# A change to a kernel

A Trainium2 kernel in raw Bass. Each change is traced through the code before it is run; then its result is given, and at the end why.

## The inputs

From the reference program:

~~~python
kernel_name = 'mk_conv_attn_hybrid_d2_conv_nhwc256_r4_e3a4cd'
~~~

The reference program's inputs, by name, type and shape:

~~~text
x: float32 [8, 56, 56, 64]
L0_conv_W1: float32 [32, 64, 4]
L0_conv_B1: float32 [32, 4]
L0_conv_G1: float32 [32, 4]
L0_conv_Be1: float32 [32, 4]
L0_conv_M1: float32 [32, 4]
L0_conv_V1: float32 [32, 4]
L0_conv_W2: float32 [32, 3, 3, 4, 4]
L0_conv_B2: float32 [32, 4]
L0_conv_G2: float32 [32, 4]
L0_conv_Be2: float32 [32, 4]
L0_conv_M2: float32 [32, 4]
L0_conv_V2: float32 [32, 4]
L0_conv_W3: float32 [32, 4, 64]
L0_conv_B3: float32 [32, 64]
L0_conv_G3: float32 [32, 64]
L0_conv_Be3: float32 [32, 64]
L0_conv_M3: float32 [32, 64]
L0_conv_V3: float32 [32, 64]
L1_attn_W_qkv: float32 [192, 64]
L1_attn_W_proj: float32 [64, 64]
L1_attn_b_proj: float32 [64]
L1_attn_temperature: float32 [1]
L1_ffn_W_gat: float32 [64, 16]
L1_ffn_att_src: float32 [4, 4]
L1_ffn_att_dst: float32 [4, 4]
L1_ffn_b_gat: float32 [16]
L1_ffn_ln_gamma: float32 [16]
L1_ffn_ln_beta: float32 [16]
L1_ffn_W1: float32 [4, 64, 128]
L1_ffn_b1: float32 [4, 128]
L1_ffn_W2: float32 [4, 128, 64]
L1_ffn_b2: float32 [4, 64]
L1_ffn_edge_index: int32 [2, 262144]
~~~

## The kernel

This version passes the check below. Parts that the changes do not touch are left out, as marked.

~~~python
from contextlib import ExitStack
import numpy as np
import concourse.bass as bass
from concourse import mybir
F32 = mybir.dt.float32
BF16 = mybir.dt.bfloat16
I32 = mybir.dt.int32
ALU = mybir.AluOpType
ACT = mybir.ActivationFunctionType
AX = mybir.AxisListType
N, H, W, C = 8, 56, 56, 64
PATHS, DP = 32, 4
CHUNKS = PATHS * C // 128
ROWS = 8
TILES = H // ROWS
PIX = ROWS * W
SUB = 4
TOK = PIX // SUB
TOKENS = N * H * W
BN_EPS, LN_EPS = 1e-3, 1e-5
HEADS, HD = 8, 8
HALO = 3
QROWS = QCOLS = 4
QB = QROWS * QCOLS
WIN = QROWS + 2 * HALO
KEYS = WIN * WIN
STRIPS = H // QROWS
BLOCKS = W // QCOLS
SPIX = QROWS * W
FEATURES = QROWS + 16
KROWS = C + FEATURES
PH, PW = H + 2 * HALO, W + 2 * HALO
def ahead(n, t, k):
    return n + (t + k) // TILES, (t + k) % TILES
def wait(eng, semaphore, value):
    if not isinstance(value, int) or value > 0:
        eng.wait_ge(semaphore, value)
class Link:
    def __init__(self, eng, semaphore):
        self.eng, self.semaphore, self.n = eng, semaphore, 0
    def __call__(self, instruction):
        self.n += 1
        instruction.then_inc(self.semaphore, 1)
        self.eng.wait_ge(self.semaphore, self.n)
class Strip:
    def __init__(self, turn, par):
        self.turn, self.par, self.i = turn, par, turn * 2 + par
    def step(self, k):
        return Strip(self.turn + (self.par + k) // 2, (self.par + k) % 2)
def mask_features():
    far = -float(2 ** 100)
    keys = np.zeros((STRIPS, FEATURES, WIN, PW), np.float32)
    for s in range(STRIPS):
        for ky in range(WIN):
            row = QROWS * s + ky - HALO
            for j in range(QROWS):
                if abs(ky - HALO - j) > HALO or not 0 <= row < H:
                    keys[s, j, ky, :] = far
    for x in range(PW):
        near = {c % 16 for c in range(W) if abs(c - (x - HALO)) <= HALO} if 0 <= x - HALO < W else set()
        for j in range(16):
            if j not in near:
# ... lines 63 to 71 stand in the diff
LOW = EF // 128
SRC_BITS = 15
def partition_signs():
    bits = (np.arange(128)[:, None] >> np.arange(8)) & 1
    cols = [bits[:, 0]] + [bits[:, j - 1] ^ bits[:, j] for j in range(1, 7)] + [bits[:, 6]]
    return (1 - 2 * np.stack(cols, axis=1)).astype(np.float32)
EXPERTS, GHEADS = 4, 4
GH = GHEADS * EXPERTS
# ... lines 80 to 82 left out
JC = 7
# ... lines 84 to 86 left out
FC = 128
NFC = EF // FC
HOT = 8
AHEAD = 4
STATE = 2 * GHEADS + GH
# ... lines 92 to 104 left out
class Sort:
# ... lines 106 to 128 left out
    def vector_steps(self, dve, bank):
        now, steps, turns = 0, 0, 0
        out = []
        def one(kind, args, now, steps, turns, half):
            if half == 0:
                wait(dve, self.stepped, steps)
                wait(dve, self.turn_done, turns * self.ROUNDS)
# ... lines 136 to 149 left out
        def copy_back(now, turns, r):
            dve.wait_ge(self.turn_ready, turns * self.ROUNDS + r + 1)
            size = LOW // self.ROUNDS
            dve.tensor_copy(self.buffers[1 - now][:].rearrange("h (p l) -> h l p", l=LOW)[:, r * size:(r + 1) * size, :],
                            bank[:].rearrange("h (l p) -> h l p", p=128)).then_inc(self.turn_done, 1)
# ... lines 155 to 168 left out
        slot, at = 0, {}
# ... lines 170 to 173 left out
    def turn(self, pe, bank, ident, now, steps, turns, r):
        pe.wait_ge(self.stepped, steps)
        wait(pe, self.turn_done, turns * self.ROUNDS + r)
# ... lines 177 to 181 left out
def conv_phase(nc, io, t1_dram, q_dram, kpad_dram, vpad_dram, sorted_dram):
    with ExitStack() as ctx:
        sb = lambda name, shape, dt=F32: ctx.enter_context(nc.sbuf_tensor(name, shape, dt))
        ps = lambda name, shape: ctx.enter_context(nc.psum_tensor(name, shape, F32))
        semaphores = []
        def sem(name):
            semaphores.append(ctx.enter_context(nc.semaphore(name)))
            return semaphores[-1]
        ident = sb("c_ident", [128, 128])
# ... lines 191 to 196 left out
        pair = sb("c_pair", [128, 2])
# ... lines 198 to 222 left out
        t1 = sb("t1", [TOK, TILES, SUB, C])
# ... lines 224 to 249 left out
        const_in = sem("const_in")
# ... lines 251 to 265 left out
        t1_view = t1_dram.rearrange("(n t s p) c -> n t p s c", n=N, t=TILES, s=SUB)
        xc_view = io["x_ch"].rearrange("c n (t q) -> n t c q", t=TILES)
        N_CONST = 13
# ... lines 269 to 277 left out
        with nc.Block() as block:
            @block.sync
            def _(sp):
                loads = [(ident[:], io["ident"]), (pathmask[:], io["pathmask"]), (fold[:], io["fold"]),
# ... lines 282 to 289 left out
                for dst, src in loads:
                    sp.dma_start(dst, src).then_inc(const_in, 16)
# ... lines 292 to 318 left out
                def image(n, last):
                    for t in range(TILES):
                        if not last:
                            sp.wait_ge(u_done, n * TILES + t + 1)
                            load_x(n + 1, t)
                        stores(n, t)
# ... lines 325 to 338 left out
            def _(pe):
# ... lines 340 to 405 left out
                def image(n, first, last):
                    for t in range(TILES):
                        if not (last and t + 3 >= TILES):
                            reduce_1x1(*ahead(n, t, 3))
                        others = {}
                        if not (first and t == 0):
                            others[FOLD_AT] = lambda at=ahead(n, t, -1): to_tokens(*at)
                        if not (first and t <= 1):
                            others[TURN_AT] = lambda at=ahead(n, t, -2): z_to_channels(*at)
                            others[PROJECT_AT] = lambda at=ahead(n, t, -2): project(*at)
                        expand(n, t, [] if last and t + 2 >= TILES else conv3(*ahead(n, t, 2)), others)
# ... lines 417 to 429 left out
            def _(act):
# ... lines 431 to 441 left out
                def h1_relu(n, t):
                    g = n * TILES + t
                    act.wait_ge(a1_ready, g + 1)
                    act.activation(h1[:, ROWS * t + 1:ROWS * (t + 1) + 1, 1:W + 1],
                                   psH1[:, 0:PIX].rearrange("p (y x) -> p y x", x=W),
                                   ACT.Relu, bias=s1[:, 1:2], scale=s1[:, 0:1]).then_inc(h1_done, 1)
                def h2_relu(n, t):
                    act.wait_ge(c_ready, n * TILES + t + 1)
                    act.activation(h2[:, SLOT[t]], psH2[:, 0:PIX], ACT.Relu, bias=s2[:, 1:2], scale=s2[:, 0:1]).then_inc(h2_done, 1)
# ... lines 451 to 464 left out
                def relu(n, t, first):
# ... lines 466 to 468 left out
                    act.activation(t1[:, t], usum[:], ACT.Relu).then_inc(t1_done, 1)
# ... lines 470 to 476 left out
                def qkv(n, t, first):
# ... lines 478 to 488 left out
                    act.activation(v[:, t], psV[0:TOK, 0:SUB * C].rearrange("p (s c) -> p s c", c=C), ACT.Copy).then_inc(v_done, 1)
                def image(n, first, last):
                    for t in range(TILES):
                        if not (last and t + 3 >= TILES):
                            h1_relu(*ahead(n, t, 3))
                        if not (last and t + 1 >= TILES):
                            second_part(*ahead(n, t, 1))
                            store_parts(*ahead(n, t, 1))
                        if not (first and t == 0):
                            relu(*ahead(n, t, -1), first)
                        if not (first and t <= 1):
                            turned(*ahead(n, t, -2))
                        if not (last and t + 1 >= TILES):
                            stack_parts(*ahead(n, t, 1))
                        if not (first and t <= 1):
                            qkv(*ahead(n, t, -2), first)
                        if not (last and t + 2 >= TILES):
                            h2_relu(*ahead(n, t, 2))
                        if not (first and t == 0):
                            layernorm(*ahead(n, t, -1))
# ... lines 509 to 526 left out
            def _(dve):
                dve.wait_ge(const_in, 16 * N_CONST)
# ... lines 529 to 563 left out
                dve.tensor_tensor(w3p[:, 2, :].rearrange("p (a c) -> p a c", a=2), w3r[:], w3p[:, 1, :].rearrange("p (a c) -> p a c", a=2), ALU.subtract).then_inc(weights, 1)
                base = link.n
                LN_STEPS = 6
                def layernorm_ops(n, t):
# ... lines 568 to 575 left out
                    def total():
                        dve.wait_ge(t1_done, g + 1)
                        dve.tensor_reduce(st(0), t1[:, t], AX.X, ALU.add).then_inc(ln_step, 1)
# ... lines 579 to 581 left out
                    def center():
                        dve.wait_ge(ln_step, at(2))
                        dve.tensor_tensor(cen[:], t1[:, t], bc(1), ALU.add).then_inc(ln_step, 1)
                    def square():
                        dve.wait_ge(ln_step, at(3))
                        dve.tensor_tensor(sq[:], cen[:], cen[:], ALU.mult).then_inc(ln_step, 1)
                    def squares():
                        dve.wait_ge(ln_step, at(4))
                        dve.tensor_reduce(st(2), sq[:], AX.X, ALU.add).then_inc(ln_step, 1)
# ... lines 591 to 593 left out
                    def inverse():
                        dve.wait_ge(std_done, g + 1)
                        dve.reciprocal(st(5), st(4)).then_inc(ln_step, 1)
                    def scale():
# ... lines 598 to 610 left out
                def rest(n, t):
                    g = n * TILES + t
                    dve.wait_ge(part_done[0], g + 1)
                    wait(dve, split_done, g)
                    dve.tensor_tensor(h2r[:], h2[:, SLOT[t]], h2p[:, SLOT[t], 0], ALU.subtract).then_inc(rest_done, 1)
                def last_part(n, t):
                    g = n * TILES + t
                    dve.wait_ge(part_done[1], g + 1)
                    dve.tensor_tensor(h2p[:, SLOT[t], 2], h2r[:], h2p[:, SLOT[t], 1], ALU.subtract).then_inc(split_done, 1)
                def tile(n, t, pending):
                    g = n * TILES + t
                    for c in range(CHUNKS):
                        for k, at in enumerate(SORT_SLOTS):
                            if at == c and g * len(SORT_SLOTS) + k in sort_at:
                                sort_at.pop(g * len(SORT_SLOTS) + k)()
                        if g + 1 < N * TILES:
# ... lines 627 to 645 left out
                for n in range(N):
                    for t in range(TILES):
                        tile(n, t, [] if n == 0 and t == 0 else layernorm_ops(*ahead(n, t, -1)))
                for op in layernorm_ops(N - 1, TILES - 1):
# ... lines 650 to 652 left out
        clear(nc, semaphores)
def attention_phase(nc, io, t1_dram, q_dram, kpad_dram, vpad_dram, t2_dram):
    with ExitStack() as ctx:
        sb = lambda name, shape, dt=F32: ctx.enter_context(nc.sbuf_tensor(name, shape, dt))
        sb2 = lambda name, shape: [sb(f"{name}{i}", shape) for i in range(2)]
        ps = lambda name, shape: ctx.enter_context(nc.psum_tensor(name, shape, F32))
        semaphores = []
# ... lines 660 to 748 stand in the diff
                    pool.wait_ge(kq_loaded[par], 48 * (st.turn + 1))
# ... lines 750 to 776 stand in the diff
                def scores(st):
                    i, par = st.i, st.par
# ... lines 779 to 785 stand in the diff
                                          q_exp[par][:, blk].rearrange("k h m -> k (h m)"),
                                          keys[par][:].rearrange("k (y x) -> k y x", x=PW)[:, :, x:x + WIN],
                                          start=True, stop=True)
# ... lines 789 to 796 stand in the diff
                                             prob[par][:, blk * KEYS:(blk + 1) * KEYS], ident[:])
                        m.then_inc(pt_ready, 1)
# ... lines 799 to 902 stand in the diff
    with ExitStack() as ctx:
        sb = lambda name, shape, dt=F32: ctx.enter_context(nc.sbuf_tensor(name, shape, dt))
        sem = lambda name: ctx.enter_context(nc.semaphore(name))
        key = sb("i_key", [128, EF], I32)
        dst = sb("i_dst", [128, EF], I32)
        part_i = sb("i_part", [128, EF], I32)
        dstf = sb("i_dstf", [128, EF])
        out = sb("i_out", [128, NFC, 6, FC])
        first = sb("i_first", [128, 1], I32)
        ends = sb("i_ends", [128, 2])
        const_in = sem("const_in"); step = sem("step"); digits = sem("digits"); limits = sem("limits"); stored = sem("stored")
        chunks = lambda a: a[:].rearrange("p (k f) -> p k f", f=FC)
        with nc.Block() as block:
            @block.sync
            def _(sp):
                sp.dma_start(key[:].bitcast(F32), key_dram).then_inc(const_in, 16)
                sp.wait_ge(digits, 1)
                sp.dma_start(digit_dram.rearrange("k p d f -> p k d f"), out[:, :, 4:6, :]).then_inc(stored, 16)
                sp.dma_start(first_dram, first[:]).then_inc(stored, 16)
# ... lines 922 to 926 left out
            def _(dve):
                done = Link(dve, step)
                dve.wait_ge(const_in, 16)
# ... lines 930 to 934 left out
                dve.tensor_copy(first[:], dst[:, 0:1])
# ... lines 936 to 946 left out
def table_phase(nc, io, t2_dram, z_dram, table_dram, adst_dram):
    with ExitStack() as ctx:
        sb = lambda name, shape, dt=F32: ctx.enter_context(nc.sbuf_tensor(name, shape, dt))
        sb2 = lambda name, shape: [sb(f"{name}{i}", shape) for i in range(2)]
        ps = lambda name, shape: ctx.enter_context(nc.psum_tensor(name, shape, F32))
        sem = lambda name: ctx.enter_context(nc.semaphore(name))
        ident = sb("t_ident", [128, 128])
# ... lines 954 to 956 left out
        t2 = sb2("t_t2", [128, JC, C])
        cen = sb2("t_cen", [128, JC, C])
        sq = sb2("t_sq", [128, JC, C])
        z = sb2("t_z", [128, JC, C])
        stat = sb2("t_stat", [128, 6, JC])
# ... lines 962 to 968 left out
        const_in = sem("const_in"); weights = sem("weights")
        loaded = [sem(f"loaded{i}") for i in range(2)]
        stored = [sem(f"stored{i}") for i in range(2)]
        step = sem("step"); cen_done = sem("cen_done"); sq_done = sem("sq_done"); var_done = sem("var_done")
        std_done = sem("std_done"); inv_done = sem("inv_done"); z_done = sem("z_done")
        zt_ready = sem("zt_ready"); zt_done = sem("zt_done"); row_ready = sem("row_ready"); row_done = sem("row_done")
        t2_view = t2_dram.rearrange("(p k j) c -> k p j c", p=128, j=JC)
# ... lines 976 to 978 left out
        PARTS = [(0, 4), (4, JC)]
# ... lines 980 to 983 left out
        with nc.Block() as block:
            @block.sync
            def _(sp):
                sp.dma_start(ident[:], io["ident"]).then_inc(const_in, 16)
                sp.dma_start(wg[:, 0:GH], io["wgat"]).then_inc(const_in, 16)
                for k, name in enumerate(("att_src", "att_dst")):
                    sp.dma_start(att[:, k, :], io[name].rearrange("(a h) e -> a (h e)", a=1).to_broadcast([C, GH])).then_inc(const_in, 16)
                sp.dma_start(t2[0][:], t2_view[0]).then_inc(loaded[0], 16)
                sp.dma_start(t2[1][:], t2_view[1]).then_inc(loaded[1], 16)
# ... lines 993 to 999 left out
                with sp.Fori(0, NCH // 2 - 1) as turn:
                    for par in range(2):
                        sp.wait_ge(cen_done, turn * 2 + par + 1)
                        sp.dma_start(t2[par][:], t2_view[turn * 2 + par + 2]).then_inc(loaded[par], 16)
# ... lines 1004 to 1009 left out
            def _(dve):
                dve.wait_ge(const_in, 64)
# ... lines 1012 to 1019 left out
                def layernorm(turn, par):
# ... lines 1021 to 1023 left out
                    dve.tensor_reduce(st(0), t2[par][:], AX.X, ALU.add).then_inc(step, 1)
# ... lines 1025 to 1030 left out
                    dve.tensor_reduce(st(2), sq[par][:], AX.X, ALU.add).then_inc(step, 1)
# ... lines 1032 to 1034 left out
                    dve.reciprocal(st(5), st(4)).then_inc(inv_done, 1)
                every_chunk(dve, layernorm)
            @block.gpsimd
            def _(pool):
                def squares_and_scale(turn, par):
# ... lines 1040 to 1042 left out
                    pool.wait_ge(inv_done, k + 1)
# ... lines 1044 to 1079 left out
def edge_phase(nc, io, z_dram, table_dram, adst_dram, digit_dram, edge_dram, node_dram, first_dram, b_dram, state_dram, y_dram):
    with ExitStack() as ctx:
        sb = lambda name, shape, dt=F32: ctx.enter_context(nc.sbuf_tensor(name, shape, dt))
        sb2 = lambda name, shape, dt=F32: [sb(f"{name}{i}", shape, dt) for i in range(2)]
        sem = lambda name: ctx.enter_context(nc.semaphore(name))
# ... lines 1085 to 1098 left out
        row = [sb(f"e_row{i}", [128, FC, ROW]) for i in range(AHEAD)]
# ... lines 1100 to 1103 left out
        part = sb("e_part", [128, FC, GH])
# ... lines 1105 to 1113 left out
        const_in = sem("const_in"); weights_in = sem("weights_in"); zeroed = sem("zeroed"); b_zeroed = sem("b_zeroed"); b_placed = sem("b_placed")
# ... lines 1115 to 1120 left out
        GROUPS = FC // HOT
        b_filled = sem("b_filled"); summed = sem("summed"); leaked = sem("leaked"); maxed = sem("maxed")
# ... lines 1123 to 1132 left out
        with nc.Block() as block:
# ... lines 1134 to 1202 left out
            def _(dve):
# ... lines 1204 to 1239 left out
                def scans(turn, s):
# ... lines 1241 to 1243 left out
                    st, last = state[par], state[1 - par][:, FC - 1, :]
# ... lines 1245 to 1348 left out
def join_phase(nc, io, state_dram, node_dram, first_dram, ends_dram, sums_dram):
    with ExitStack() as ctx:
        sb = lambda name, shape, dt=F32: ctx.enter_context(nc.sbuf_tensor("j_" + name, shape, dt))
        sem = lambda name: ctx.enter_context(nc.semaphore(name))
        ident = sb("ident", [128, 128]); last_pos = sb("last_pos", [128, 1])
# ... lines 1354 to 1366 left out
        sums = sb("sums", [128, 128, STATE])
# ... lines 1368 to 1370 left out
        const_in = sem("const_in"); ix_in = sem("ix_in"); widened = sem("widened"); turned = sem("turned"); step = sem("step")
# ... lines 1372 to 1376 left out
        with nc.Block() as block:
# ... lines 1378 to 1408 left out
            def _(dve):
# ... lines 1410 to 1420 left out
                dve.tensor_copy(wide[:, 3:5, :], ends[:].unsqueeze(2).to_broadcast([128, 2, GH])).then_inc(widened, 1)
# ... lines 1422 to 1455 left out
                dve.tensor_tensor(fdrop[:, 1, :], head_of(0), fixed[:, 0:GHEADS], ALU.subtract).then_inc(fix_limited, 1)
# ... lines 1457 to 1463 left out
            def _(pe):
                pe.wait_ge(const_in, 64)
# ... lines 1466 to 1474 left out
            def _(act):
                act.wait_ge(limited, 1)
                act.activation(weight[:], drop[:], ACT.Exp).then_inc(exped, 1)
                act.wait_ge(fix_limited, 1)
                act.activation(fw[:], fdrop[:], ACT.Exp).then_inc(fix_exped, 1)
def output_phase(nc, io, table_dram, adst_dram, sums_dram, y_dram, t2_dram, out_dram):
    with ExitStack() as ctx:
        sb = lambda name, shape, dt=F32: ctx.enter_context(nc.sbuf_tensor("g_" + name, shape, dt))
        sem = lambda name: ctx.enter_context(nc.semaphore(name))
        SLOTS, NCH = 4, JT // JC
        row = sb("row", [128, JT, ROW]); adst = sb("adst", [128, JT, GHEADS]); sums = sb("sums", [128, JT, STATE])
        consts = sb("consts", [128, 3, GH])
# ... lines 1487 to 1493 left out
        t2 = [sb(f"t2_{i}", [128, JC, C]) for i in range(SLOTS)]
# ... lines 1495 to 1503 left out
        t2_view = t2_dram.rearrange("(p k j) c -> k p j c", p=128, j=JC)
# ... lines 1505 to 1510 left out
        def scale(eng, turn, s):
            k = turn * SLOTS + s
            return eng.tensor_tensor(scaled[s % 2][:].rearrange("p j e c -> p (j e) c"), y[s][:].rearrange("p j e c -> p (j e) c"),
                                     gate[:].rearrange("p j e -> p (j e)")[:, bass.ds(k * (JC * EXPERTS), JC * EXPERTS)]
                                     .unsqueeze(2).to_broadcast([128, JC * EXPERTS, C]), ALU.mult).then_inc(scale_done[s % 2], 1)
        with nc.Block() as block:
            @block.sync
            def _(sp):
                sp.dma_start(row[:], by_token(table_dram)).then_inc(rows_in, 16)
                sp.dma_start(adst[:], by_token(adst_dram)).then_inc(rows_in, 16)
                sp.dma_start(sums[:], by_token(sums_dram)).then_inc(rows_in, 16)
                for k, name in enumerate(("b_gat", "ln_gamma", "ln_beta")):
                    sp.dma_start(consts[:, k, :], io[name].rearrange("(a h) -> a h", a=1).to_broadcast([128, GH])).then_inc(rows_in, 16)
                def load(turn, s):
                    sp.dma_start(y[s][:].rearrange("p j e c -> p j (e c)"), y_view[turn * SLOTS + s]).then_inc(y_in[s], 16)
                    sp.dma_start(t2[s][:], t2_view[turn * SLOTS + s]).then_inc(y_in[s], 16)
# ... lines 1527 to 1540 left out
            def _(dve):
# ... lines 1542 to 1547 left out
                dve.tensor_tensor(drop[:, 1], top[:], score[:], ALU.subtract).then_inc(dropped, 1)
# ... lines 1549 to 1578 left out
                dve.tensor_tensor(rel[:], best[:], along(high[:], EXPERTS), ALU.subtract).then_inc(related, 1)
# ... lines 1580 to 1583 left out
                done(dve.reciprocal(high[:], high[:]))
                dve.tensor_tensor(gate[:], gate[:], along(high[:], EXPERTS), ALU.mult).then_inc(gated, 1)
                dve.wait_ge(gated, 1)
                with dve.Fori(0, NCH // SLOTS) as turn:
                    for s in range(SLOTS):
                        use = turn * (SLOTS // 2) + s // 2
                        if s % 2 == 0:
                            dve.wait_ge(y_in[s], (turn + 1) * 32)
                            dve.wait_ge(mixed, turn * SLOTS + s)
                            scale(dve, turn, s)
                        dve.wait_ge(scale_done[s % 2], use + 1)
                        dve.wait_ge(res_ready[s % 2], use)
                        dve.tensor_reduce(mix[s % 2][:], scaled[s % 2][:].rearrange("p j e c -> p j c e"), AX.X, ALU.add)\
                           .then_inc(mixed, 1)
            @block.gpsimd
            def _(pool):
                pool.wait_ge(gated, 1)
                def add(turn, s):
# ... lines 1602 to 1604 left out
                    pool.tensor_tensor(res[s][:], mix[s % 2][:], t2[s][:], ALU.add).then_inc(res_ready[s % 2], 1)
                with pool.Fori(0, NCH // SLOTS) as turn:
                    for s in range(0, SLOTS, 2):
# ... lines 1608 to 1610 left out
                        scale(pool, turn, s + 1)
# ... lines 1612 to 1614 left out
            def _(act):
                act.wait_ge(dropped, 1)
                act.activation(weight[:], drop[:], ACT.Exp).then_inc(weighed, 1)
# ... lines 1618 to 1620 left out
                act.activation(gate[:], rel[:], ACT.Exp).then_inc(exped, 1)
def host_layout(inputs):
# ... lines 1623 to 1627 left out
    out = {
        "x": f(x),
        "x_ch": f(x.reshape(N, H * W, C).transpose(2, 0, 1)),
# ... lines 1631 to 1634 left out
        "bn3": f(np.stack([conv(k + "3").reshape(CHUNKS, 128).T for k in ("B", "G", "Be", "M", "V")], axis=1)),
        "bn3e": f(np.stack([np.repeat(conv(k + "3"), DP, axis=0) for k in ("G", "V")], axis=1)),
        "wqkv": f(g("L1_attn_W_qkv").T),
        "temperature": f(g("L1_attn_temperature")),
        "ident": np.eye(128, dtype=np.float32),
        "pathmask": np.kron(np.eye(PATHS), np.ones((DP, 1))).astype(np.float32),
        "pair": np.tile(np.kron(np.eye(2), np.ones((DP, 1))), (CHUNKS, 1)).astype(np.float32),
        "fold": np.concatenate([np.eye(C)] * 2).astype(np.float32),
# ... lines 1643 to 1648 stand in the diff
    out["wgat"], out["att_src"], out["att_dst"] = f(ffn("W_gat")), f(ffn("att_src")), f(ffn("att_dst"))
    for name in ("b_gat", "ln_gamma", "ln_beta"):
        out[name] = f(ffn(name))
    out["ffn_w1"] = f(ffn("W1").transpose(1, 0, 2))
    out["ffn_b1"] = f(ffn("b1").T)
    out["ffn_w2"] = f(ffn("W2").transpose(1, 0, 2))
    out["ffn_b2"] = f(ffn("b2").reshape(1, EXPERTS * C))
# ... lines 1656 to 1661 left out
def build_program(nc, io, out):
    dram = lambda name, shape, dt=F32: nc.dram_tensor("scratch_" + name, shape, dt, kind="Internal").ap()
    t1 = dram("t1", [TOKENS, C]); t2 = dram("t2", [TOKENS, C])
    q = dram("q", [C, N, H * W]); kpad = dram("kpad", [C, N, PH, PW]); vpad = dram("vpad", [N, PH, PW, C])
# ... lines 1666 to 1668 left out
    first = dram("first", [128, 1], I32); ends = dram("ends", [128, 2])
    b = dram("b", [EDGES, GHEADS]); state = dram("state", [EDGES, STATE]); sums = dram("sums", [TOKENS, STATE])
    y = dram("y", [TOKENS, EXPERTS * C])
    conv_phase(nc, io, t1, q, kpad, vpad, ordered)
    attention_phase(nc, io, t1, q, kpad, vpad, t2)
    index_phase(nc, io, ordered, digit, edge, first, ends)
    table_phase(nc, io, t2, z, table, adst)
    edge_phase(nc, io, z, table, adst, digit, edge, node, first, b, state, y)
    join_phase(nc, io, state, node, first, ends, sums)
    output_phase(nc, io, table, adst, sums, y, t2, out)
def kernel(**inputs):
# ... lines 1680 to 1682 left out
    arrays, io = {}, {}
    for name, a in host_layout(inputs).items():
        arrays["in_" + name] = a
        io[name] = nc.dram_tensor("in_" + name, a.shape, mybir.dt.from_np(a.dtype), kind="ExternalInput").ap()
    out = nc.dram_tensor("out", [N, H, W, C], F32, kind="ExternalOutput").ap()
# ... lines 1688 to 1690 left out
~~~

## The check

Each version is built for the chip and then run in the instruction-level simulator with its race detector on. The run must end, and the outputs must be finite and agree with the reference within bounds. A version can fail by a data race, a semaphore race, a deadlock, NaN or inf, wrong values, a read of memory that it has not written, or a refusal by the build. The simulator fills memory that was never written with NaN and refuses most reads of bytes that still belong to an earlier tile.

## Change 1, to the kernel above

~~~diff
--- before.py
+++ after.py
@@ -63,9 +63,9 @@
                 keys[:, QROWS + j, :, x] = far
     queries = np.zeros((FEATURES, BLOCKS, HEADS, QROWS, QCOLS), np.float32)
     for j in range(QROWS):
-        queries[j, :, :, j, :] = 1
+        queries[j, :, :, j, :] = -1
     for x in range(W):
-        queries[QROWS + x % 16, x // QCOLS, :, :, x % QCOLS] = 1
+        queries[QROWS + x % 16, x // QCOLS, :, :, x % QCOLS] = -1
     return keys.reshape(STRIPS, FEATURES, WIN * PW), queries.reshape(FEATURES, BLOCKS, HEADS, QB)
 EDGES = 262144
 EF = EDGES // 128
@@ -660,89 +660,97 @@
         def sem(name):
             semaphores.append(ctx.enter_context(nc.semaphore(name)))
             return semaphores[-1]
+        HALF = BLOCKS // 2
+        HPIX = HALF * QB
+        SX = W // 2
         ident = sb("a_ident", [128, 128])
+        spreadmask = sb("a_spreadmask", [C, HEADS])
         headmask = sb("a_headmask", [2 * C, HEADS])
-        wproj = sb("a_wproj", [C, C])
-        bproj = sb("a_bproj", [TOK, C])
+        wproj = sb("a_wproj", [2 * C, 2, C])
+        bproj = sb("a_bproj", [HPIX, C])
         keys = sb2("keys", [KROWS, WIN * PW])
         q = sb2("q", [C, SPIX])
         q_exp = sb2("q_exp", [KROWS, BLOCKS, HEADS, QB])
-        val = sb2("val", [KEYS, BLOCKS, 2 * C])
-        t1 = sb2("t1", [TOK, 2, C])
+        val = sb2("val", [KEYS, BLOCKS, C])
+        t1 = sb2("t1", [HPIX, 2, C])
         prob = sb2("prob", [128, BLOCKS * KEYS])
-        mx = sb2("mx", [128, BLOCKS])
+        low = sb2("low", [128, BLOCKS])
+        sums = sb2("sums", [128, BLOCKS])
+        inv = sb("inv", [128, BLOCKS])
         prob_t = sb("prob_t", [KEYS, BLOCKS, 128])
-        own = sb2("own", [2 * C, 4, HEADS, QB])
-        sums = sb("sums", [2 * C, BLOCKS, QB])
-        inv = sb("inv", [C, BLOCKS, QB])
-        o_ch = sb2("o_ch", [C, SPIX])
-        t2a = sb2("t2a", [TOK, 2, C])
-        t2 = sb2("t2", [TOK, 2, C])
+        own = sb("own", [2 * C, HALF, HEADS, QB])
+        o_ch = sb2("o_ch", [2 * C, HPIX])
+        t2a = sb2("t2a", [HPIX, 2, C])
+        t2 = sb2("t2", [HPIX, 2, C])
         psS = [ps(f"psS{i}", [128, 512]) for i in range(3)]
         psP = [ps(f"psP{i}", [128, 512]) for i in range(2)]
         psO = [ps(f"psO{i}", [128, 512]) for i in range(2)]
         psM = ps("psM", [128, 512])
         BANKS = [(0, 5), (5, 10), (10, 14)]
         GROUPS = [(0, 4), (4, 8), (8, 12), (12, 14)]
-        const_in = sem("const_in")
-        ones_set = sem("ones_set")
+        PARTS = [(0, 4), (4, 7)]
+        const_in = sem("const_in"); zeroed = sem("zeroed")
         kq_loaded = [sem(f"kq_loaded{i}") for i in range(2)]
         v_loaded = [sem(f"v_loaded{i}") for i in range(2)]
         t1_loaded = [sem(f"t1_loaded{i}") for i in range(2)]
         t2_stored = [sem(f"t2_stored{i}") for i in range(2)]
-        exp_q = sem("exp_q"); s_ready = sem("s_ready"); mx_done = sem("mx_done"); sub_done = sem("sub_done")
-        exp_done = sem("exp_done"); pt_ready = sem("pt_ready"); pt_done = sem("pt_done")
-        pv_ready = sem("pv_ready"); own_done = sem("own_done"); summed = sem("summed"); inv_done = sem("inv_done")
-        o_done = sem("o_done"); pr_ready = sem("pr_ready")
-        t2a_done = sem("t2a_done"); t2_done = sem("t2_done")
-        t1_view = t1_dram.rearrange("(i r p) c -> i p r c", r=2, p=TOK)
-        t2_view = t2_dram.rearrange("(i r p) c -> i p r c", r=2, p=TOK)
-        consts = [(ident[:], "ident"), (headmask[0:C], "headmask"), (headmask[C:2 * C], "headmask"), (wproj[:], "wproj")]
+        exp_q = sem("exp_q"); s_ready = sem("s_ready"); low_done = sem("low_done")
+        exp_done = sem("exp_done"); inv_done = sem("inv_done"); norm_done = sem("norm_done")
+        pt_ready = sem("pt_ready"); pt_done = sem("pt_done")
+        pv_ready = sem("pv_ready"); own_done = sem("own_done"); folded = sem("folded"); o_done = sem("o_done")
+        pr_ready = sem("pr_ready"); t2a_done = sem("t2a_done"); t2_done = sem("t2_done")
+        by_half = lambda a: a.rearrange("(i y r x) c -> i y x r c", y=QROWS, r=2, x=SX)
+        t1_view, t2_view = by_half(t1_dram), by_half(t2_dram)
+        consts = [(ident[:], "ident"), (spreadmask[:], "spreadmask"), (headmask[0:C], "headmask"), (headmask[C:2 * C], "headmask"),
+                  (wproj[0:C, 0], "wproj"), (wproj[C:2 * C, 1], "wproj")]
         N_CONST = len(consts) + 1 + 2
         PAIRS = N * STRIPS // 2
         def windows(n, y):
             row = vpad_dram[n, bass.ds(y, 1)]
             return bass.AP(row.tensor, row.offset, [[C, WIN], [QCOLS * C, BLOCKS], [1, C]])
-        def every_strip(eng, step):
-            step(Strip(0, 0), True, False)
-            step(Strip(0, 1), False, False)
-            with eng.Fori(1, PAIRS - 1) as turn:
-                step(Strip(turn, 0), False, False)
-                step(Strip(turn, 1), False, False)
-            step(Strip(PAIRS - 1, 0), False, False)
-            step(Strip(PAIRS - 1, 1), False, True)
+        def every_strip(step):
+            def pair(turn, first, last):
+                step(Strip(turn, 0), first, last)
+                step(Strip(turn, 1), False, last)
+            return pair
         with nc.Block() as block:
             @block.sync
             def _(sp):
+                sp.wait_ge(zeroed, 1)
                 for dst, name in consts:
                     sp.dma_start(dst, io[name]).then_inc(const_in, 16)
-                sp.dma_start(bproj[:], io["bproj"].rearrange("(a b) -> a b", a=1).to_broadcast([TOK, C])).then_inc(const_in, 16)
+                sp.dma_start(bproj[:], io["bproj"].rearrange("(a b) -> a b", a=1).to_broadcast([HPIX, C])).then_inc(const_in, 16)
                 for par in range(2):
                     sp.dma_start(q_exp[par][C:KROWS], io["qfeat"]).then_inc(const_in, 16)
-                def loads(n, s, par, i):
+                def load_kq(n, s, par, i):
                     wait(sp, s_ready, 3 * i - 3)
                     sp.dma_start(keys[par][0:C, :],
                                  kpad_dram[:, n, bass.ds(s * QROWS, WIN), :].rearrange("c y x -> c (y x)")).then_inc(kq_loaded[par], 16)
                     sp.dma_start(keys[par][C:KROWS, :], io["kfeat"][bass.ds(s, 1)].rearrange("o f x -> (o f) x")).then_inc(kq_loaded[par], 16)
                     wait(sp, exp_q, i - 1)
                     sp.dma_start(q[par][:], q_dram[:, n, bass.ds(s * SPIX, SPIX)]).then_inc(kq_loaded[par], 16)
-                    wait(sp, pv_ready, 4 * i - 4)
+                def load_val(n, s, par, i):
+                    wait(sp, pv_ready, 2 * i - 2)
                     for ky in range(WIN):
-                        sp.dma_start(val[par][ky * WIN:(ky + 1) * WIN, :, 0:C], windows(n, s * QROWS + ky)).then_inc(v_loaded[par], 16)
-                sp.wait_ge(ones_set, 2)
-                for par in range(2):
-                    loads(0, par, par, par)
-                with sp.Fori(1, STRIPS // 2) as pair:
-                    for par in range(2):
-                        loads(0, pair * 2 + par, par, pair * 2 + par)
+                        sp.dma_start(val[par][ky * WIN:(ky + 1) * WIN], windows(n, s * QROWS + ky)).then_inc(v_loaded[par], 16)
+                def image(n):
+                    first = n * STRIPS
+                    load_kq(n, 0, 0, first)
+                    if not (isinstance(n, int) and n == 0):
+                        load_val(n - 1, STRIPS - 1, 1, first - 1)
+                    load_kq(n, 1, 1, first + 1)
+                    load_val(n, 0, 0, first)
+                    with sp.Fori(1, STRIPS // 2) as pair:
+                        for par in range(2):
+                            load_kq(n, pair * 2 + par, par, first + pair * 2 + par)
+                            load_val(n, pair * 2 + par - 1, 1 - par, first + pair * 2 + par - 1)
+                image(0)
                 with sp.Fori(1, N) as n:
-                    with sp.Fori(0, STRIPS // 2) as pair:
-                        for par in range(2):
-                            loads(n, pair * 2 + par, par, n * STRIPS + pair * 2 + par)
+                    image(n)
+                load_val(N - 1, STRIPS - 1, 1, N * STRIPS - 1)
             @block.gpsimd
             def _(pool):
-                for par in range(2):
-                    pool.memset(val[par][:], 1.0).then_inc(ones_set, 1)
+                pool.memset(wproj[:], 0.0).then_inc(zeroed, 1)
                 pool.wait_ge(const_in, 16 * N_CONST)
                 def spread_q(st):
                     i, par = st.i, st.par
@@ -750,27 +758,35 @@
                     wait(pool, s_ready, 3 * i - 3)
                     pool.tensor_tensor(q_exp[par][0:C],
                                        q[par][:].rearrange("c (b m) -> c b m", m=QB).unsqueeze(2).to_broadcast([C, BLOCKS, HEADS, QB]),
-                                       headmask[0:C].unsqueeze(1).unsqueeze(3).to_broadcast([C, BLOCKS, HEADS, QB]),
+                                       spreadmask[:].unsqueeze(1).unsqueeze(3).to_broadcast([C, BLOCKS, HEADS, QB]),
                                        ALU.mult).then_inc(exp_q, 1)
                 def add_bias(st):
                     i, par = st.i, st.par
                     pool.wait_ge(t2a_done, i + 1)
-                    wait(pool, t2_stored[par], 16 * (st.turn))
-                    pool.tensor_tensor(t2[par][:], t2a[par][:], bproj[:].unsqueeze(1).to_broadcast([TOK, 2, C]), ALU.add)\
+                    wait(pool, t2_stored[par], 32 * (st.turn))
+                    pool.tensor_tensor(t2[par][:], t2a[par][:], bproj[:].unsqueeze(1).to_broadcast([HPIX, 2, C]), ALU.add)\
                         .then_inc(t2_done, 1)
                     pool.wait_ge(t2_done, i + 1)
-                    pool.dma_start(t2_view[i], t2[par][:]).then_inc(t2_stored[par], 16)
+                    for r in range(2):
+                        pool.dma_start(t2_view[i, :, :, r], t2[par][:, r]).then_inc(t2_stored[par], 16)
                 def step(st, first, last):
-                    if not last and not (isinstance(st.turn, int) and st.turn == PAIRS - 1):
-                        spread_q(st.step(2))
+                    if not last:
+                        spread_q(Strip(st.turn + 1, st.par))
                     if not first:
-                        add_bias(st.step(-1))
+                        add_bias(Strip(st.turn - 1, st.par))
+                def pair(turn, first, last):
+                    step(Strip(turn, 0), first, last)
+                    step(Strip(turn, 1), first, last)
                 spread_q(Strip(0, 0))
                 spread_q(Strip(0, 1))
-                every_strip(pool, step)
+                pair(0, True, False)
+                with pool.Fori(1, PAIRS - 1) as turn:
+                    pair(turn, False, False)
+                pair(PAIRS - 1, False, True)
+                add_bias(Strip(PAIRS - 1, 0))
                 add_bias(Strip(PAIRS - 1, 1))
                 for par in range(2):
-                    pool.wait_ge(t2_stored[par], 16 * PAIRS)
+                    pool.wait_ge(t2_stored[par], 32 * PAIRS)
             @block.tensor
             def _(pe):
                 pe.wait_ge(const_in, 16 * N_CONST)
@@ -779,7 +795,7 @@
                     pe.wait_ge(exp_q, i + 1)
                     pe.wait_ge(kq_loaded[par], 48 * (st.turn + 1))
                     for bank, (a, b) in enumerate(BANKS):
-                        wait(pe, sub_done, 3 * i - 3 + bank + 1)
+                        wait(pe, exp_done, 3 * i - 3 + bank + 1)
                         for blk in range(a, b):
                             x = blk * QCOLS
                             m = pe.matmul(psS[bank][:, (blk - a) * KEYS:(blk - a + 1) * KEYS],
@@ -789,8 +805,8 @@
                         m.then_inc(s_ready, 1)
                 def turn_probs(st):
                     i, par = st.i, st.par
+                    pe.wait_ge(norm_done, i + 1)
                     for k, (a, b) in enumerate(GROUPS):
-                        pe.wait_ge(exp_done, 3 * i + (1, 2, 3, 3)[k])
                         wait(pe, pt_done, 4 * i + k - 1)
                         for blk in range(a, b):
                             m = pe.transpose(psP[k % 2][0:KEYS, (blk - a) * 128:(blk - a + 1) * 128],
@@ -799,104 +815,131 @@
                 def weigh_values(st):
                     i, par = st.i, st.par
                     pe.wait_ge(v_loaded[par], 16 * WIN * (st.turn + 1))
-                    for k, (a, b) in enumerate(GROUPS):
-                        pe.wait_ge(pt_done, 4 * i + k + 1)
-                        wait(pe, own_done, 4 * i + k - 1)
-                        for blk in range(a, b):
-                            m = pe.matmul(psO[k % 2][:, (blk - a) * 128:(blk - a + 1) * 128], val[par][:, blk, :],
-                                          prob_t[:, blk, :], start=True, stop=True)
+                    pe.wait_ge(pt_done, 4 * i + 4)
+                    for part, (a, b) in enumerate(PARTS):
+                        wait(pe, own_done, 2 * i - 2 + part + 1)
+                        for half in range(2):
+                            for blk in range(a, b):
+                                m = pe.matmul(psO[part][half * C:(half + 1) * C, (blk - a) * 128:(blk - a + 1) * 128],
+                                              val[par][:, half * HALF + blk, :], prob_t[:, half * HALF + blk, :], start=True, stop=True)
                         m.then_inc(pv_ready, 1)
                 def project(st):
                     i, par = st.i, st.par
                     pe.wait_ge(o_done, i + 1)
                     wait(pe, t2a_done, i)
-                    for r in range(2):
-                        m = pe.matmul(psM[0:TOK, SPIX + r * C:SPIX + (r + 1) * C], o_ch[par][:, r * TOK:(r + 1) * TOK], wproj[:],
-                                      start=True, stop=True)
-                    m.then_inc(pr_ready, 1)
+                    pe.matmul(psM[0:HPIX, 0:2 * C], o_ch[par][:], wproj[:].rearrange("k r c -> k (r c)"),
+                              start=True, stop=True).then_inc(pr_ready, 1)
                 def step(st, first, last):
                     turn_probs(st)
                     if not last:
-                        scores(st.step(1))
+                        scores(Strip(st.turn + 1, st.par))
                     if not first:
                         project(st.step(-1))
                     weigh_values(st)
+                pair = every_strip(step)
                 scores(Strip(0, 0))
-                every_strip(pe, step)
+                scores(Strip(0, 1))
+                pair(0, True, False)
+                with pe.Fori(1, PAIRS - 1) as turn:
+                    pair(turn, False, False)
+                pair(PAIRS - 1, False, True)
                 project(Strip(PAIRS - 1, 1))
             @block.scalar
             def _(act):
+                act.wait_ge(const_in, 16 * N_CONST)
                 def exponentials(st):
                     i, par = st.i, st.par
+                    wait(act, pt_ready, 4 * i - 4)
                     for bank, (a, b) in enumerate(BANKS):
-                        act.wait_ge(sub_done, 3 * i + bank + 1)
-                        p = prob[par][:, a * KEYS:b * KEYS]
-                        act.activation(p, p, ACT.Exp).then_inc(exp_done, 1)
+                        act.wait_ge(low_done, 3 * i + bank + 1)
+                        for blk in range(a, b):
+                            m = act.activation(prob[par][:, blk * KEYS:(blk + 1) * KEYS],
+                                               psS[bank][:, (blk - a) * KEYS:(blk - a + 1) * KEYS], ACT.Exp,
+                                               bias=low[par][:, blk:blk + 1], scale=-1.0, accum_out=sums[par][:, blk:blk + 1])
+                        m.then_inc(exp_done, 1)
                 def copy_probs(st):
                     i, par = st.i, st.par
                     for k, (a, b) in enumerate(GROUPS):
                         act.wait_ge(pt_ready, 4 * i + k + 1)
                         if k == 0:
-                            wait(act, pv_ready, 4 * i)
+                            wait(act, pv_ready, 2 * i)
                         act.activation(prob_t[:, a:b, :], psP[k % 2][0:KEYS, 0:(b - a) * 128].rearrange("k (b m) -> k b m", m=128),
                                        ACT.Copy).then_inc(pt_done, 1)
                 def load_t1(st):
                     i, par = st.i, st.par
                     wait(act, t2a_done, i - 1)
-                    act.dma_start(t1[par][:], t1_view[i]).then_inc(t1_loaded[par], 16)
+                    for r in range(2):
+                        act.dma_start(t1[par][:, r], t1_view[i, :, :, r]).then_inc(t1_loaded[par], 16)
                 def step(st, first, last):
+                    copy_probs(st)
                     load_t1(st)
-                    copy_probs(st)
                     if not last:
-                        exponentials(st.step(1))
+                        exponentials(Strip(st.turn + 1, st.par))
+                pair = every_strip(step)
                 exponentials(Strip(0, 0))
-                every_strip(act, step)
+                exponentials(Strip(0, 1))
+                pair(0, True, False)
+                with act.Fori(1, PAIRS - 1) as turn:
+                    pair(turn, False, False)
+                pair(PAIRS - 1, False, True)
             @block.vector
             def _(dve):
                 dve.wait_ge(const_in, 16 * N_CONST)
-                def subtract_max(st):
+                def lowest(st):
                     i, par = st.i, st.par
+                    wait(dve, exp_done, 3 * i - 3)
                     for bank, (a, b) in enumerate(BANKS):
                         dve.wait_ge(s_ready, 3 * i + bank + 1)
-                        s = psS[bank][:, 0:(b - a) * KEYS].rearrange("p (b k) -> p b k", k=KEYS)
-                        dve.tensor_reduce(mx[par][:, a:b], s, AX.X, ALU.max).then_inc(mx_done, 1)
-                        dve.wait_ge(mx_done, 3 * i + bank + 1)
-                        dve.tensor_tensor(prob[par][:, a * KEYS:b * KEYS].rearrange("p (b k) -> p b k", k=KEYS), s,
-                                          mx[par][:, a:b].unsqueeze(2).to_broadcast([128, b - a, KEYS]), ALU.subtract)\
-                           .then_inc(sub_done, 1)
+                        dve.tensor_reduce(low[par][:, a:b], psS[bank][:, 0:(b - a) * KEYS].rearrange("p (b k) -> p b k", k=KEYS), AX.X, ALU.min)\
+                           .then_inc(low_done, 1)
+                def normalise(st):
+                    i, par = st.i, st.par
+                    dve.wait_ge(exp_done, 3 * i + 3)
+                    wait(dve, norm_done, i)
+                    dve.reciprocal(inv[:], sums[par][:]).then_inc(inv_done, 1)
+                    dve.wait_ge(inv_done, i + 1)
+                    p = prob[par][:].rearrange("p (b k) -> p b k", k=KEYS)
+                    dve.tensor_tensor(p, p, inv[:].unsqueeze(2).to_broadcast([128, BLOCKS, KEYS]), ALU.mult).then_inc(norm_done, 1)
                 def own_head(st):
                     i, par = st.i, st.par
-                    for k, (a, b) in enumerate(GROUPS):
-                        n = b - a
-                        dve.wait_ge(pv_ready, 4 * i + k + 1)
-                        dve.tensor_tensor(own[k % 2][:, 0:n], psO[k % 2][:, 0:n * 128].rearrange("p (b h m) -> p b h m", h=HEADS, m=QB),
-                                          headmask[:].unsqueeze(1).unsqueeze(3).to_broadcast([2 * C, n, HEADS, QB]),
+                    wait(dve, o_done, i)
+                    for part, (a, b) in enumerate(PARTS):
+                        dve.wait_ge(pv_ready, 2 * i + part + 1)
+                        dve.tensor_tensor(own[:, a:b], psO[part][:, 0:(b - a) * 128].rearrange("c (b h m) -> c b h m", h=HEADS, m=QB),
+                                          headmask[:].unsqueeze(1).unsqueeze(3).to_broadcast([2 * C, b - a, HEADS, QB]),
                                           ALU.mult).then_inc(own_done, 1)
-                        dve.wait_ge(own_done, 4 * i + k + 1)
-                        dve.tensor_reduce(sums[:, a:b, :], own[k % 2][:, 0:n].rearrange("p b h m -> p b m h"), AX.X, ALU.add)\
-                           .then_inc(summed, 1)
-                    dve.wait_ge(summed, 4 * i + 4)
-                    dve.reciprocal(inv[:], sums[C:2 * C]).then_inc(inv_done, 1)
-                    dve.wait_ge(inv_done, i + 1)
+                    dve.wait_ge(own_done, 2 * i + 2)
+                    dve.tensor_tensor(own[:, :, 0:4], own[:, :, 0:4], own[:, :, 4:8], ALU.add).then_inc(folded, 1)
+                    dve.wait_ge(folded, 2 * i + 1)
+                    dve.tensor_tensor(own[:, :, 0:2], own[:, :, 0:2], own[:, :, 2:4], ALU.add).then_inc(folded, 1)
+                    dve.wait_ge(folded, 2 * i + 2)
                     wait(dve, pr_ready, i - 1)
-                    dve.tensor_tensor(o_ch[par][:].rearrange("c (y b x) -> c b y x", y=QROWS, x=QCOLS),
-                                      sums[0:C].rearrange("c b (y x) -> c b y x", x=QCOLS),
-                                      inv[:].rearrange("c b (y x) -> c b y x", x=QCOLS), ALU.mult).then_inc(o_done, 1)
+                    square = lambda h: own[:, :, h].rearrange("c b (y x) -> c b y x", x=QCOLS)
+                    dve.tensor_tensor(o_ch[par][:].rearrange("c (y b x) -> c b y x", y=QROWS, x=QCOLS), square(0), square(1), ALU.add)\
+                       .then_inc(o_done, 1)
                 def residual(st):
                     i, par = st.i, st.par
                     dve.wait_ge(pr_ready, i + 1)
-                    dve.wait_ge(t1_loaded[par], 16 * (st.turn + 1))
+                    dve.wait_ge(t1_loaded[par], 32 * (st.turn + 1))
                     wait(dve, t2_done, i - 1)
-                    dve.tensor_tensor(t2a[par][:], psM[0:TOK, SPIX:SPIX + 2 * C].rearrange("p (r c) -> p r c", c=C), t1[par][:],
+                    dve.tensor_tensor(t2a[par][:], psM[0:HPIX, 0:2 * C].rearrange("p (r c) -> p r c", c=C), t1[par][:],
                                       ALU.add).then_inc(t2a_done, 1)
                 def step(st, first, last):
+                    if not last or st.par == 0:
+                        normalise(st.step(1))
                     if not last:
-                        subtract_max(st.step(1))
+                        lowest(Strip(st.turn + 1, st.par))
                     if not first:
                         residual(st.step(-1))
                     own_head(st)
-                subtract_max(Strip(0, 0))
-                every_strip(dve, step)
+                pair = every_strip(step)
+                lowest(Strip(0, 0))
+                lowest(Strip(0, 1))
+                normalise(Strip(0, 0))
+                pair(0, True, False)
+                with dve.Fori(1, PAIRS - 1) as turn:
+                    pair(turn, False, False)
+                pair(PAIRS - 1, False, True)
                 residual(Strip(PAIRS - 1, 1))
         clear(nc, semaphores)
 def index_phase(nc, io, key_dram, digit_dram, edge_dram, first_dram, ends_dram):
@@ -1643,6 +1686,7 @@
     }
     out["kfeat"], out["qfeat"] = mask_features()
     out["headmask"] = np.kron(np.eye(HEADS), np.ones((HD, 1))).astype(np.float32)
+    out["spreadmask"] = -out["headmask"]
     out["wproj"] = f(g("L1_attn_W_proj").T)
     out["bproj"] = f(g("L1_attn_b_proj"))
     ffn = lambda name: g("L1_ffn_" + name)
~~~

### Trace

1. Hunks in order.
- `mask_features`: the query features change from 1 to -1.
- Buffers: new `spreadmask`, `low`, `sums` [128, 14] x2, `inv` [128, 14], a single `own` [128, 7, 8, 16], `o_ch` [128, 112], `wproj` [128, 2, 64], `val` without its ones columns, and `t1`/`t2a`/`t2` on 112 partitions.
- Semaphores: `zeroed`, `low_done`, `norm_done` and `folded` are new. `ones_set`, `mx_done`, `sub_done` and `summed` go.
- SP: `load_kq` and `load_val` are split and staggered.
- Pool: negated spread, `add_bias` two strips late, two stores per strip.
- PE: scores run two strips ahead, `psO[part]` is written in two partition halves, and there is one projection matmul.
- ACT: `Exp` reads PSUM with `bias`, `scale=-1.0` and `accum_out`.
- DVE: minimum, normalise, a fold over heads, residual.
- Host: `spreadmask`.

2. Sign. `spreadmask = -headmask` and the -1 features make psS hold -S, with masked keys at +2^100 or +2^101. `ALU.min` gives -max(S). ACTIVATE computes func(scale*x + bias), per the Trainium skill's page "ScalarE: Activation LUTs", so the result is exp(S - max S), and masked keys give exp(-2^100) = 0. Every row of `q_exp` is negated: 0:64 by Pool, 64:84 by `qfeat`. The values are right.

3. Constants. There are six entries in `consts`, plus bproj, plus two qfeat, so N_CONST = 9 and the waits are for 144. Could the memset of `wproj` land after its DMA? `sp.wait_ge(zeroed, 1)` precedes both. `wproj[0:C,0]` and `wproj[C:2C,1]` hold the weights and the other quarters hold zeros: block diagonal. `io["spreadmask"]` comes from the host line. Pool's wait for 144 covers the mask.

4. psS. `scores(i)` bank b waits `exp_done` 3i-3+b+1, which is exponentials(i-1) on that bank. That in turn waited `low_done`, so the DVE read is over too. For i=1, bank 0 needs exp_done 1. For i=111, bank 2 needs 333 = 3*110+3. Could DVE and ACT read one bank together? ACT waits `low_done` 3i+bank+1 for each bank, which closes the collision.

5. `low` and `sums`. `lowest(i)` waits exp_done 3i-3, the end of exponentials(i-2), before rewriting low[par]. exponentials(i) waits pt_ready 4i-4, the end of turn_probs(i-2), which waited norm_done i-1. So prob[par] and sums[par] have been read by normalise(i-2) and by the transposes. `accum_out` writes one column per block, all 14 columns across BANKS, before exp_done 3i+3.

6. Normalise. It waits exp_done 3i+3. `inv` is rewritten only after norm_done i, and its reader waits inv_done i+1. Same-engine read-after-write therefore has a semaphore each time. PE waits norm_done i+1 before the transposes.

7. Transposes and prob_t. Group k waits pt_done 4i+k-1, the copy two groups back in psP[k%2]. prob_t is rewritten after pv_ready 2i, the end of weigh_values(i-1). weigh_values(i) waits pt_done 4i+4.

8. psO halves. The output is [64, 128] at partitions 0 or 64, the stationary operand is `val[par][:, half*HALF+blk, :]` with 100 rows and 64 columns, and the widest part is 4*128 = 512 fp32, one bank. Does `start=True` on half 1 spoil half 0? The page "PSUM — Partial Sum Buffer" says the zero region clears only bits, on the quadrants written, and each group here is a single matmul, so nothing is lost. Start partition 64 is a legal column tile. One increment on the last matmul suffices, because that page has matmuls complete in program order. The rewrite waits own_done 2i-2+part+1, which is own_head(i-1) of that part.

9. own_head. own[:,0:4] and own[:,4:7] are masked, and own_done 2i+2 is waited. The folds 8→4 and 4→2 wait folded 2i+1 and 2i+2, then square(0)+square(1) goes to o_ch. In-place folds overlap exactly. The single `own` is reused after o_done i. o_ch[par] waits pr_ready i-1, which is project(i-2). Column order (y b x) is y*28+4b+x, 4*7*4 = 112.

10. Projection. lhsT is [128,112] and rhs [128,128], giving psM[0:112, 0:128] with column r*64+c. PE waits t2a_done i. residual(i) waits pr_ready i+1. The projection is ordered on both sides.

11. DRAM views. `(i y r x) c` with 4*2*28 = 224 tokens matches one strip. `t1_view[i,:,:,r]` is [4,28,64] and `t1[par][:, r]` is [112,64]: shapes differ, but both have 7168 elements in the same order y*28+x. Would the build refuse this? The SBUF side steps partitions only in dim 0. The page "DMA: Bandwidth & Descriptors" chooses one engine count that divides the slowest dimension of both sides, and it does not ask that the two sides have the same shape. Whether the builder compares shapes is not printed; this remains a small risk.

12. DMA counts. t1: 2*16 per strip, wait 32*(turn+1), and the next load waits t2a_done i-1, so no later increments can fill an earlier wait. t2: wait 32*turn before rewriting, and finally 32*56. kq: three DMAs, 48 per turn, with the next load behind s_ready 3i-3. v: ten DMAs, 160 per turn, with the next load behind pv_ready 2i-2, after weigh_values(i-2) consumed its wait.

13. SP order. kq0, kq1, v0, kq2, v1, kq3, v2, kq4, v3. kq2 needs s_ready 3; v2 needs pv_ready 2. At an image boundary: kq(14), v(13), kq(15), v(14), then kq(16), v(15). Parity is right: strip 13 goes to val[1]. The final load_val(111) needs pv_ready 220 from strip 109.

14. Deadlock, first trips. PE does scores 0, then 1 (needs exp 0, which needs lowest 0). DVE: lowest 0, 1, normalise 0, then step 0: normalise 1, lowest 2, own_head 0. PE step 0: turn_probs 0 (norm 1), scores 2 (exp 1), weigh 0. ACT: exp 0, 1, copy 0, exp 2. Each need is met earlier. Step 1: scores 3 needs exp 2; project 0 needs own_head 0; residual 0 needs project 0. The t1 load for strip 2 needs t2a_done 1, from DVE step 1.

15. Middle and last. In step i, Pool does spread_q(i+2) (s_ready 3i+3, and kq i+2 issued behind v of i at most) and then add_bias(i-2) (t2a_done i-1, from DVE step i-1). residual(i), in step i+1, wants t2_done i-1 from that add_bias. No cycle forms. Last pair: step 110 normalises 111 because `st.par == 0`; step 111 does not. Residuals cover 0..110 plus the trailing 111; Pool ends with add_bias 110 and 111.

16. Memory. PSUM is 3+2+2+1 = 8 banks. SBUF is near 55 KB per partition, far under the limit.

17. Weighing. No ordering gap, unwritten read or cycle turned up. The riskiest new accesses are the ACT read of psS beside DVE, closed by `act.wait_ge(low_done, 3 * i + bank + 1)`, and the unequal DMA shapes, closed only by equal counts. `accum_out` completion is taken to be carried by the returned instruction. The forecast is a pass, with a build refusal as the leading alternative.

Verdict before the run: it passes the check (chance of passing: 84 in 100).

### Result

The version passed the check. It also gave the right result on a Trainium2 chip.

## Why change 1 passed

A near version failed with a data race:

~~~text
PsumBankConflict: PSUM bank conflict (core 0): PE WRITE(psM) and the earlier PE WRITE(psM) both use PSUM bank 7, partitions 0-31, and nothing orders them: the earlier instruction is PE instruction #2507 and engine PE is only synchronized with PE instructions through #2486. PSUM collision: two Tensor Engine matmuls from different row tiles (stationary operands at SBUF partitions 0 and 64, tiling mode 64x128) write the same PSUM bank quadrant (partitions 0-111 and 0-111) without ordering. The PE array runs different row tiles of one tiling mode concurrently; on trn2 this is NRT error 1004 (PSUM_COLLISION) at 4 or more fp32 columns per matmul and silently wrong sums at 1-2 columns.
[cut]
~~~

From that version to this one:

~~~diff
--- before.py
+++ after.py
@@ -667,5 +667,5 @@
         spreadmask = sb("a_spreadmask", [C, HEADS])
         headmask = sb("a_headmask", [2 * C, HEADS])
-        wproj = sb("a_wproj", [2 * C, C])
+        wproj = sb("a_wproj", [2 * C, 2, C])
         bproj = sb("a_bproj", [HPIX, C])
         keys = sb2("keys", [KROWS, WIN * PW])
@@ -690,5 +690,5 @@
         GROUPS = [(0, 4), (4, 8), (8, 12), (12, 14)]
         PARTS = [(0, 4), (4, 7)]
-        const_in = sem("const_in")
+        const_in = sem("const_in"); zeroed = sem("zeroed")
         kq_loaded = [sem(f"kq_loaded{i}") for i in range(2)]
         v_loaded = [sem(f"v_loaded{i}") for i in range(2)]
@@ -703,5 +703,5 @@
         t1_view, t2_view = by_half(t1_dram), by_half(t2_dram)
         consts = [(ident[:], "ident"), (spreadmask[:], "spreadmask"), (headmask[0:C], "headmask"), (headmask[C:2 * C], "headmask"),
-                  (wproj[0:C], "wproj"), (wproj[C:2 * C], "wproj")]
+                  (wproj[0:C, 0], "wproj"), (wproj[C:2 * C, 1], "wproj")]
         N_CONST = len(consts) + 1 + 2
         PAIRS = N * STRIPS // 2
@@ -717,4 +717,5 @@
             @block.sync
             def _(sp):
+                sp.wait_ge(zeroed, 1)
                 for dst, name in consts:
                     sp.dma_start(dst, io[name]).then_inc(const_in, 16)
@@ -750,4 +751,5 @@
             @block.gpsimd
             def _(pool):
+                pool.memset(wproj[:], 0.0).then_inc(zeroed, 1)
                 pool.wait_ge(const_in, 16 * N_CONST)
                 def spread_q(st):
@@ -826,8 +828,6 @@
                     pe.wait_ge(o_done, i + 1)
                     wait(pe, t2a_done, i)
-                    for r in range(2):
-                        m = pe.matmul(psM[0:HPIX, r * C:(r + 1) * C], o_ch[par][r * C:(r + 1) * C, :], wproj[r * C:(r + 1) * C, :],
-                                      start=True, stop=True)
-                    m.then_inc(pr_ready, 1)
+                    pe.matmul(psM[0:HPIX, 0:2 * C], o_ch[par][:], wproj[:].rearrange("k r c -> k (r c)"),
+                              start=True, stop=True).then_inc(pr_ready, 1)
                 def step(st, first, last):
                     turn_probs(st)
~~~

The easiest place to break was `project`. `o_ch` now holds the two halves of a strip on partitions 0-63 and 64-127, each of which needs its own 64-row contraction.

The near version did this with two matmuls, `o_ch[par][r * C:(r + 1) * C, :]` against `wproj[r * C:(r + 1) * C, :]`, both writing `psM[0:HPIX, ...]`. Its message names stationary operands at SBUF partitions 0 and 64, tiling mode 64x128, both writing bank 7 on partitions 0-111. The deciding rule, stated by the message and by the page "PSUM — Partial Sum Buffer" of the Trainium skill, is that different row tiles of one tiling mode run concurrently and must not write one bank and quadrant unordered. Disjoint columns do not help.

This version issues one matmul: `psM[0:HPIX, 0:2 * C]` from `o_ch[par][:]` and `wproj[:].rearrange("k r c -> k (r c)")`. With 128 contraction rows there is one row tile. `wproj[0:C, 0]` and `wproj[C:2 * C, 1]` carry the weights, and `pool.memset(wproj[:], 0.0)` zeroes the other quarters, so the halves do not mix. `sp.wait_ge(zeroed, 1)` keeps the memset ahead of the loads.

`weigh_values` also writes each `psO` bank with several matmuls, for two halves, but every stationary operand starts at partition 0, so all share one row tile; the two halves' outputs lie on different partitions (0-63 and 64-127), so the halves are column tiles.

The trace in hindsight. The forecast was right. Steps 3 and 10 hold the decisive facts: a block-diagonal `wproj`, and one projection matmul ordered on both sides. Step 10 never says why one matmul matters, and step 17 ranks the psS read and the DMA shapes as riskiest, so the row-tile hazard was passed over. Step 8 accepts the two-half writes to psO by zero region and column tile, without noting that both share the row tile at partition 0.

The result settles step 11's doubt: the build accepts `t1[par][:, r]` against `t1_view[i, :, :, r]`, with 7168 elements on each side. It also supports step 17's assumption that the increment on the activation covers `accum_out`.

To carry over. When operand halves move to partitions 0 and 64, check whether separate 64-row matmuls write the same PSUM bank and quadrant; if one zero-padded 128-row matmul replaces them, check that the zeros are written before the weights are loaded.
